# A change to a kernel

A Trainium2 kernel in raw Bass. Each change is traced through the code before it is run; then its result is given, and at the end why.

## The inputs

From the reference program:

~~~python
kernel_name = 'mk_decoder_postln_d1_seqx_r4_9a6dfa'
~~~

The reference program's inputs, by name, type and shape:

~~~text
x: float32 [16, 256, 512]
ctx_2048: float32 [16, 256, 512]
L0_attn_Wq: float32 [512, 512]
L0_attn_bq: float32 [512]
L0_attn_Bq: float32 [16, 512]
L0_attn_Aq: float32 [512, 16]
L0_attn_Wk: float32 [512, 512]
L0_attn_bk: float32 [512]
L0_attn_Bk: float32 [16, 512]
L0_attn_Ak: float32 [512, 16]
L0_attn_Wv: float32 [512, 512]
L0_attn_bv: float32 [512]
L0_attn_Bv: float32 [16, 512]
L0_attn_Av: float32 [512, 16]
L0_attn_Wo: float32 [512, 512]
L0_attn_bo: float32 [512]
L0_attn_Bo: float32 [16, 512]
L0_attn_Ao: float32 [512, 16]
L0_xattn_decay: float32 [1, 16, 1]
L0_ffn_w1: float32 [2048, 512]
L0_ffn_b1: float32 [2048]
L0_ffn_ln_g: float32 [2048]
L0_ffn_ln_b: float32 [2048]
L0_ffn_w2: float32 [512, 2048]
L0_ffn_b2: float32 [512]
~~~

## The kernel

This version passes the check below. Parts that the changes do not touch are left out, as marked.

~~~python
from contextlib import ExitStack
import numpy as np
import concourse.bass as bass
from concourse import mybir
F32 = mybir.dt.float32
F32R = mybir.dt.float32r
BF16 = mybir.dt.bfloat16
FP8 = mybir.dt.float8e4
ACT = mybir.ActivationFunctionType
ALU = mybir.AluOpType
AX_X = mybir.AxisListType.X
P = 128
NB = 16
T = 256
NT = T // P
D = 512
KC = D // P
HEADS = 16
HD = D // HEADS
GH = P // HD
NG = HEADS // GH
RANK = 16
LORA_SCALE = 8.0 / RANK
SM_SCALE = float(HD) ** -0.5
INNER = 2048
FC = INNER // P
FW = 512
NF = INNER // FW
# ... lines 29 to 33 left out
VAR_LIMIT = float(np.finfo(np.float32).max) / D * SCAN_SCALE * SCAN_SCALE
ROUND = 12582912.0
NPART = 3
NROW = NPART * NPART
NROWS = 3
LAST_LAG = 3
def decoder_kernel(nc, x, xT, ctxT, W, Bm, At, bq, bk, bv, bo, decay, w1T, b1, ln_g, ln_b, w2T, b2, out):
    b1_scratch = nc.dram_tensor("b1_scratch", (NPART, INNER), BF16, kind="Internal").ap()
    with ExitStack() as ctx:
        def sb(name, shape, dt):
            return ctx.enter_context(nc.sbuf_tensor(name, shape, dt))
        w_hi = {n: sb(f"w{n}_hi", [P, KC, D], F32R) for n in "qkvo"}
        w_lo = {n: sb(f"w{n}_lo", [P, KC, D], F32R) for n in "qkvo"}
        w1 = sb("w1", [P, KC, INNER], FP8)
        w2 = sb("w2", [P, FC, D], FP8)
        g_tile = sb("g_tile", [P, INNER], F32)
        b_tile = sb("b_tile", [P, INNER], F32)
        b1_rows = sb("b1_rows", [NROW, INNER], BF16)
        bo_tile = sb("bo_tile", [P, D], F32)
        b2_tile = sb("b2_tile", [P, D], F32)
        ident = sb("ident", [P, P], F32)
        ident_bf = sb("ident_bf", [P, P], BF16)
        bias_qk = sb("bias_qk", [P, 2, KC], F32)
        bv_col = sb("bv_col", [P, KC], F32)
        decay_col = sb("decay_col", [P, KC], F32)
        ones = sb("ones", [P, HD], F32)
        neg_half = sb("neg_half", [P, 1], F32)
        neg_round = sb("neg_round", [P, 1], F32)
        w_abs = sb("w_abs", [P, 8], F32)
        w_sum = sb("w_sum", [P, 2], F32)
        w_mean = sb("w_mean", [P, 2], F32)
        w_scale = sb("w_scale", [P, 2], F32)
        xT_in = sb("xT_in", [P, KC, T], F32)
        xT_hi = sb("xT_hi", [P, KC, T], F32R)
        xT_lo = sb("xT_lo", [P, KC, T], F32R)
        qk_parts = [sb(f"qk_parts{i}", [P, 4, T], F32R) for i in range(2)]
        v_sb = [sb(f"v_sb{i}", [P, NT, D], F32) for i in range(2)]
        neg_max = sb("neg_max", [P, GH, NT], F32)
        shift = sb("shift", [P, NT, GH, HD], F32R)
        shift_rows = sb("shift_rows", [P, T], F32R)
        ones_r = sb("ones_r", [P, P], F32R)
        probs = sb("probs", [P, NT, GH, T], F32)
        attn = sb("attn", [P, T], F32)
        attn_hi = sb("attn_hi", [P, KC, T], F32R)
        attn_lo = sb("attn_lo", [P, KC, T], F32R)
        rows = [sb(f"rows{i}", [P, NT, D], F32) for i in range(NROWS)]
        ctx_sb = sb("ctx_sb", [P, KC, T], F32)
# ... lines 81 to 84 left out
        x_round = sb("x_round", [P, D], F32)
        x_q = sb("x_q", [P, NT, D], BF16)
        inv_parts = sb("inv_parts", [P, NT, NROW + 1], BF16)
        xqT = sb("xqT", [P, NT, KC, P], BF16)
        invT = sb("invT", [NROW, NT, P], BF16)
        h = [sb(f"h{i}", [P, INNER], F32) for i in range(2 * NT)]
        hq = sb("hq", [P, INNER], BF16)
        hqT = sb("hqT", [P, FC, P], BF16)
        junk = sb("junk", [P, INNER], BF16)
        junk_x = sb("junk_x", [P, D], BF16)
        fz = sb("fz", [P, NT, 12], F32)
        fs = sb("fs", [P, NT, 8], F32)
        wave = ctx.enter_context(nc.psum_tensor("wave", [P, GH, FW], F32))
        bank = [wave[:, i, :] for i in range(GH)]
        bank += [ctx.enter_context(nc.psum_tensor(f"bank{i}", [P, FW], F32))[:, :] for i in range(GH, 8)]
# ... lines 100 to 103 left out
        u_const = sem("u_const")
        u_gain = sem("u_gain")
        u_w = {n: sem(f"u_w{n}") for n in "qkvo"}
        u_lora = sem("u_lora")
# ... lines 108 to 111 left out
        u_lo = sem("u_lo")
        u_fold = sem("u_fold")
        u_bo = sem("u_bo")
        u_b1 = sem("u_b1")
        u_b1_out = sem("u_b1_out")
        u_b1_in = sem("u_b1_in")
        u_ffw = [sem(f"u_ffw{i}") for i in range(2 * NT)]
        u_abs = sem("u_abs")
        u_tot = sem("u_tot")
        u_scale = sem("u_scale")
        u_mul = sem("u_mul")
        u_tern = sem("u_tern")
        PE, AC, DV, PO, SP = "pe", "act", "dve", "pool", "sp"
        table = [
# ... lines 126 to 128 left out
            (AC, "probs_ready", 8), (AC, "v_stored", 2), (AC, "x_hi", 1), (AC, "qk_hi", 8),
# ... lines 130 to 133 left out
            (DV, "qk_lo", 8), (DV, "max_done", 4), (DV, "shift_split", 8), (DV, "attn_done", 8),
            (DV, "scan_done", 5), (DV, "ln1", 8), (DV, "ln2", 10), (DV, "x_quant", 16),
# ... lines 136 to 140 left out
            (SP, "xT_loaded", 16), (SP, "x_loaded", 16), (SP, "ctx_loaded", 16), (SP, "out_stored", 32),
        ]
        per = {n: k for _, n, k in table}
        S = {n: sem(n) for _, n, _ in table}
        def wait(eng, name, b, k):
            if b * per[name] + k > 0:
                eng.wait_ge(S[name], b * per[name] + k)
# ... lines 148 to 156 left out
        users = [("y", 0, 3, "ln3", 1), ("o", 0, 1, "ln1", 1), ("o", 1, 1, "ln1", 4),
                 ("h", 2, 3, "hqT_stored", 3), ("h", 3, 3, "hqT_stored", 4), ("y", 1, 3, "ln3", 5),
                 ("r", 0, 1, "ln2", 1), ("r", 1, 1, "ln2", 4), ("v", 0, -1, "v_stored", 1),
                 ("v", 1, -1, "v_stored", 2), ("x", 0, 1, "xqT_stored", 2), ("x", 1, 1, "xqT_stored", 4),
                 ("h", 0, 2, "hqT_stored", 1), ("h", 1, 2, "hqT_stored", 2)]
        users += [("f", u, 1, "silu_done", u + 1) for u in range(8)]
        bank_no = {u[:2]: 6 + i % 2 for i, u in enumerate(users)}
        def bank_of(name, index):
            return bank[bank_no[name, index]]
        X_MAX, X_AX, X_INV, X_SC, X_MUL, X_DEQ, X_IDEQ, X_R1, X_R2, X_SS, X_MS, X_RMS = range(12)
        Z_MAX, Z_AX, Z_INV, Z_SC, Z_MUL, Z_DEQ, Z_RMS = range(7)
        H_SUM, H_NMEAN, H_VS, H_VE, H_RSTD, H_NB, H_ZSS, H_ZMS = range(8)
        def lora(m):
            t = (*rows, ctx_sb)[m][0:RANK, :, :].rearrange("p a b -> p (a b)")
            return t[:, 0:D], t[:, D:2 * D]
        staged = {n: h[i][:, :] for i, n in enumerate("qkvo")}
        def flat(t):
            return t.rearrange("p a b -> p (a b)")
        def merge_bank(m, kc):
            return bank[(4 if m == 1 else 0) + kc]
# ... lines 177 to 216 stand in the diff
                             x_q[:, 0, k * FC:(k + 1) * FC]).then_inc(u_b1_out, 16)
# ... lines 218 to 224 stand in the diff
            def load_ctx(b):
                wait(sp, "rT_ready", b - 1, 2)
                if b == 0:
                    sp.wait_ge(u_merge, 4)
                sp.dma_start(ctx_sb[:, :, :], ctxT[b]).then_inc(S["ctx_loaded"], 16)
            def load_rows(b):
                wait(sp, "out_stored", b - NROWS, 32)
                sp.dma_start(rows_of(b)[:, :, :],
                             x[b].rearrange("(q p) d -> p q d", p=P)).then_inc(S["x_loaded"], 16)
            def store_out(b, q):
                wait(sp, "ln3", b, 4 * (q + 1))
                sp.dma_start(out[b, q * P:(q + 1) * P, :], rows_of(b)[:, q, :]).then_inc(S["out_stored"], 16)
            def body(j):
                if alive(j, -1):
                    load_xT(j + 1)
                if alive(j, 3):
                    store_out(j - 3, 0)
# ... lines 242 to 249 stand in the diff
                    if alive(j, 3):
# ... lines 251 to 259 stand in the diff
        def _(po):
            po.memset(ident[:, :], 0.0).then_inc(u_pool, 1)
            po.memset(ones[:, :], 1.0).then_inc(u_pool, 1)
            po.memset(neg_half[:, :], -0.5).then_inc(u_pool, 1)
            po.memset(attn[:, :], 1.0).then_inc(u_pool, 1)
            po.memset(neg_round[:, :], -ROUND).then_inc(u_pool, 1)
            po.wait_ge(u_pool, 1)
            po.affine_select(out=ident[:, :], in_=ident[:, :], compare_op=ALU.not_equal, fill=1.0, base=0,
                             pattern=[[-1, P]], channel_multiplier=1).then_inc(u_pool, 1)
            po.wait_ge(u_pool, 6)
            po.tensor_copy(ident_bf[:, :], ident[:, :]).then_inc(u_pool, 1)
            po.tensor_copy(ones_r[:, :], attn[:, 0:P]).then_inc(u_pool, 1)
            po.wait_ge(u_pool, 8)
            po.memset(attn[:, :], 0.0).then_inc(u_pool, 1)
            po.wait_ge(u_pool, 9)
            po.tensor_copy(flat(shift[:, :, :, :].rearrange("p t j r -> p t (j r)")),
                           attn[:, :]).then_inc(u_pool, 1)
            def x_lo(b):
# ... lines 278 to 280 left out
                po.tensor_tensor(flat(xT_lo[:, :, :]), flat(xT_in[:, :, :]), flat(xT_hi[:, :, :].bitcast(F32)),
                                 ALU.subtract).then_inc(S["x_lo"], 1)
            def attn_split(b, c):
# ... lines 284 to 286 left out
                po.tensor_scalar(attn_hi[:, c, :], attn[:, :], 1.0, 0.0, ALU.mult,
                                 ALU.add).then_inc(S["attn_split"], 1)
# ... lines 289 to 291 left out
            def inverse_std(name, ln, b, q, k):
                wait(po, f"ln{ln}", b, k)
                r = rstd[:, ln - 1, q, :]
                po.tensor_scalar(r[:, 0:1], mean_var[:, ln - 1, q, 1:2], 1.0,
                                 SCAN_EPS if ln == 2 else EPS, ALU.mult, ALU.add).then_inc(S[name], 1)
                wait(po, name, b, 2 * q + 1)
                po.tensor_tensor(r[:, 1:2], r[:, 0:1], neg_half[:, :], ALU.pow).then_inc(S[name], 1)
            def res1(b):
                wait(po, "x_loaded", b, 16)
                for q in range(NT):
                    po.tensor_tensor(rows_of(b)[:, q, :], rows_of(b)[:, q, :], bo_tile[:, :],
                                     ALU.add).then_inc(S["res1"], 1)
            def res2(b):
                wait(po, "x_squared", b, 2)
                for q in range(NT):
                    wait(po, "x_quant", b, 13 + 2 * q)
                    po.tensor_tensor(rows_of(b)[:, q, :], rows_of(b)[:, q, :], b2_tile[:, :],
                                     ALU.add).then_inc(S["res2"], 1)
            def x_rms(b):
                wait(po, "x_squared", b, 2)
                wait(po, "x_quant", b - 1, 5)
                po.tensor_scalar(qx[:, X_MS, :], qx[:, X_SS, :], 1.0 / D, EPS, ALU.mult,
                                 ALU.add).then_inc(S["x_rms"], 1)
# ... lines 315 to 318 left out
            def neg_mean(b, q):
                wait(po, "gelu_done", b, q + 1)
                po.tensor_scalar(fs[:, q, H_NMEAN:H_NMEAN + 1], fs[:, q, H_SUM:H_SUM + 1], -1.0 / INNER, 0.0,
                                 ALU.mult, ALU.add).then_inc(S["h_stat"], 1)
            def h_rstd(b, q):
                f = fs[:, q, :]
                wait(po, "h_var", b, q + 1)
                po.tensor_scalar(f[:, H_VE:H_VE + 1], f[:, H_VS:H_VS + 1], 1.0 / INNER, EPS, ALU.mult,
                                 ALU.add).then_inc(S["h_stat"], 1)
# ... lines 328 to 331 left out
                po.tensor_tensor(f[:, H_NB:H_NB + 1], f[:, H_NMEAN:H_NMEAN + 1], f[:, H_RSTD:H_RSTD + 1],
                                 ALU.mult).then_inc(S["h_stat"], 1)
            def g_mul(b, q):
                wait(po, "h_normed", b, q + 1)
                po.tensor_tensor(h_of(b, q)[:, :], h_of(b, q)[:, :], g_tile[:, :], ALU.mult).then_inc(S["g_mul"], 1)
            def z_rms(b, q):
# ... lines 338 to 340 left out
                po.tensor_scalar(f[:, H_ZMS:H_ZMS + 1], f[:, H_ZSS:H_ZSS + 1], 1.0 / INNER, EPS, ALU.mult,
                                 ALU.add).then_inc(S["z_rms"], 1)
# ... lines 343 to 347 left out
            po.wait_ge(u_bo, 1)
            po.wait_ge(u_const, 16 * 10)
# ... lines 350 to 391 left out
        def _(ac):
            def weight_hi(m, n):
                ac.wait_ge(u_merged, KC * (m + 1))
                ac.activation(flat(w_hi[n][:, :, :]), staged[n], ACT.Identity).then_inc(u_hi, 1)
# ... lines 396 to 401 left out
            def x_hi(b):
                wait(ac, "xT_loaded", b, 16)
                wait(ac, "qk_ready", b - 1, 4)
                wait(ac, "v_ready", b - 1, 2)
                ac.activation(flat(xT_hi[:, :, :]), flat(xT_in[:, :, :]), ACT.Identity).then_inc(S["x_hi"], 1)
            def qk_hi(b, c):
                wait(ac, "qk_ready", b, c + 1)
                wait(ac, "shifted_ready", b, c - 1)
                for i in range(2):
                    ac.activation(qk_parts[c % 2][:, 1 + i, :], bank[5][:, i * T:(i + 1) * T], ACT.Identity,
                                  bias=bias_qk[:, i, c:c + 1]).then_inc(S["qk_hi"], 1)
            def shiftT(b, c):
                wait(ac, "shiftT_ready", b, c + 1)
                wait(ac, "shifted_ready", b, c)
                ac.activation(shift_rows[:, :], bank[0][:, 0:T], ACT.Identity).then_inc(S["shiftT_stored"], 1)
            def v_store(b, q):
                wait(ac, "pv_ready", b - 2, 4)
                wait(ac, "v_ready", b, q + 1)
                ac.activation(v_sb[b % 2][:, q, :], bank_of("v", q), ACT.Identity).then_inc(S["v_stored"], 1)
            def ctx_square(b):
                wait(ac, "ctx_loaded", b, 16)
                ac.activation(flat(ctx_sb[:, :, :]), flat(ctx_sb[:, :, :]), ACT.Square,
# ... lines 424 to 431 left out
            def xqT_store(b, q):
# ... lines 433 to 435 left out
                ac.activation(xqT[:, q, :, :].rearrange("p a b -> p (a b)"), t[:, 0:D],
                              ACT.Identity).then_inc(S["xqT_stored"], 1)
                ac.activation(invT[:, q, :], t[0:NROW, D:D + P], ACT.Identity).then_inc(S["xqT_stored"], 1)
# ... lines 439 to 467 left out
                else:
                    wait(ac, "z_squared", b, 1)
                ac.activation(junk[:, :], h_of(b, q)[:, :], ACT.Square,
                              accum_out=fs[:, q, H_ZSS:H_ZSS + 1]).then_inc(S["z_squared"], 1)
            def hqT_store(b, q):
                wait(ac, "y_ready", b, q)
                for half in range(2):
                    n = 2 * q + half
                    wait(ac, "hT_ready", b, n + 1)
                    ac.activation(hqT[:, half * 8:half * 8 + 8, :].rearrange("p a b -> p (a b)"),
                                  bank_of("h", n).bitcast(BF16), ACT.Identity).then_inc(S["hqT_stored"], 1)
            def ternary_store(n):
                dst = w1[:, n, :] if n < 4 else flat(w2[:, 4 * (n - 4):4 * (n - 3), :])
                ac.wait_ge(u_mul, 2 * n + 2)
                ac.activation(dst, h[n % 4][:, :], ACT.Identity, bias=neg_round[:, :],
                              saturate=False).then_inc(u_tern, 1)
            def weight_sums(n):
                ac.wait_ge(u_ffw[n % 4], 16 * (n // 4 + 1))
# ... lines 486 to 491 stand in the diff
            ac.wait_ge(u_const, 16 * 10)
            qk_hi(0, 0)
            qk_hi(0, 1)
            weight_hi(3, "o")
            v_store(0, 0)
            v_store(0, 1)
            shiftT(0, 0)
            def body(j):
                if alive(j, 0):
                    probs_of(j, 0)
                if alive(j, 2):
                    h_var(j - 2, 0)
                if alive(j, 0):
# ... lines 505 to 516 stand in the diff
                    qk_hi(j, 3)
                if alive(j, -1):
                    x_hi(j + 1)
                if alive(j, 3):
# ... lines 521 to 532 stand in the diff
                if alive(j, -1):
                    qk_hi(j + 1, 0)
                if alive(j, 2):
                    h_norm(j - 2, 1)
                if alive(j, -1):
# ... lines 538 to 549 stand in the diff
                if alive(j, -1):
                    v_store(j + 1, 1)
                if alive(j, 1):
                    x_square(j - 1)
                if alive(j, 0):
                    probs_of(j, 3)
                if alive(j, -1):
                    qk_hi(j + 1, 1)
                if alive(j, 2):
                    z_square(j - 2, 1)
                if alive(j, 1):
                    xqT_store(j - 1, 0)
# ... lines 562 to 573 stand in the diff
                if alive(j, -1):
                    shiftT(j + 1, 0)
                if alive(j, 1):
                    silu(j - 1, 1)
                    gelu(j - 1, 0)
                    gelu(j - 1, 1)
            batches(body)
        @block.vector
        def _(dv):
            def merge(m, n):
                dv.wait_ge(u_w[n], 16)
                dv.wait_ge(u_merge, m + 1)
                for kc in range(KC):
# ... lines 587 to 597 stand in the diff
                                 op=ALU.max, negate=True).then_inc(S["max_done"], 1)
            def shift_split(b, c):
                maxes = neg_max[:, :, :].rearrange("p j t -> p t j")
                wait(dv, "max_done", b, c + 1)
                wait(dv, "shiftT_ready", b, c)
                dv.tensor_copy(shift[:, :, :, 0], maxes).then_inc(S["shift_split"], 1)
                wait(dv, "shift_split", b, 2 * c + 1)
                dv.tensor_tensor(shift[:, :, :, 1], maxes, shift[:, :, :, 0].bitcast(F32),
                                 ALU.subtract).then_inc(S["shift_split"], 1)
            def qk_lo(b, c):
                wait(dv, "qk_hi", b, 2 * (c + 1))
                for i in range(2):
                    parts = qk_parts[c % 2]
                    dv.scalar_tensor_tensor(parts[:, 3 * i, :], bank[5][:, i * T:(i + 1) * T],
                                            bias_qk[:, i, c:c + 1], parts[:, 1 + i, :].bitcast(F32), ALU.add,
                                            ALU.subtract).then_inc(S["qk_lo"], 1)
            def attn_norm(b, c):
                wait(dv, "pv_ready", b, c + 1)
                wait(dv, "attn_done", b, 2 * c)
                wait(dv, "attn_split", b, 2 * c)
                dv.reciprocal(attn[:, :], bank[4][:, T:2 * T]).then_inc(S["attn_done"], 1)
                wait(dv, "attn_done", b, 2 * c + 1)
                dv.tensor_tensor(attn[:, :], bank[4][:, 0:T], attn[:, :], ALU.mult).then_inc(S["attn_done"], 1)
            def scan(b):
                wait(dv, "ctx_squared", b, 1)
                for c in range(KC):
                    dv.tensor_tensor_scan(ctx_sb[:, c, :], decay_col[:, c:c + 1].to_broadcast([P, T]),
                                          ctx_sb[:, c, :], 0.0, ALU.mult, ALU.add).then_inc(S["scan_done"], 1)
                wait(dv, "scan_done", b, KC)
                dv.tensor_scalar(flat(ctx_sb[:, :, :]), flat(ctx_sb[:, :, :]), STATE_MAX, -STATE_MAX, ALU.min,
# ... lines 628 to 634 left out
            def normalise(ln, b, q, x_rows):
                r = rstd[:, ln - 1, q, 1:2]
                wait(dv, f"rstd{ln}", b, 2 * (q + 1))
                if ln == 2:
                    dv.scalar_tensor_tensor(r, mean_var[:, ln - 1, q, 1:2], VAR_LIMIT, r, ALU.is_le,
                                            ALU.mult).then_inc(S["ln2"], 1)
                    wait(dv, "ln2", b, 7 + 2 * q)
                dv.tensor_scalar(x_rows[:, q, :], x_rows[:, q, :], mean_var[:, ln - 1, q, 0:1], r, ALU.subtract,
                                 ALU.mult).then_inc(S[f"ln{ln}"], 1)
            def layernorm1_sum(b, q):
                wait(dv, "o_ready", b, q + 1)
                wait(dv, "res1", b, q + 1)
                dv.tensor_tensor(rows_of(b)[:, q, :], bank_of("o", q), rows_of(b)[:, q, :],
                                 ALU.add).then_inc(S["ln1"], 1)
                statistics(1, b, q, 3 * q + 1, rows_of(b)[:, q, :])
            def layernorm2_sum(b, q):
                wait(dv, "rT_ready", b, q + 1)
                wait(dv, "ln1", b, 7 + q)
                dv.scalar_tensor_tensor(rows_of(b)[:, q, :], bank_of("r", q), SCAN_SCALE, rows_of(b)[:, q, :],
                                        ALU.add, ALU.mult).then_inc(S["ln2"], 1)
                statistics(2, b, q, 3 * q + 1, rows_of(b)[:, q, :])
            def quantise_x(b):
# ... lines 657 to 666 left out
                done(dv.tensor_reduce(f(X_MAX), rows_of(b)[:, :, :], axis=AX_X, op=ALU.max,
                                      apply_absolute_value=True))
                wait(dv, "x_rms", b, 2)
                done(dv.tensor_tensor(f(X_AX), f(X_MAX), f(X_RMS), ALU.mult))
                done(dv.tensor_scalar(f(X_INV), f(X_AX), 1e-5, 1.0 / QMAX, ALU.max, ALU.mult))
                done(dv.reciprocal(f(X_SC), f(X_INV)))
                done(dv.tensor_tensor(f(X_MUL), f(X_SC), f(X_RMS), ALU.mult))
                done(dv.tensor_scalar(f(X_DEQ), f(X_INV), w_mean[:, 0:1], None, ALU.mult))
                done(dv.reciprocal(f(X_IDEQ), f(X_DEQ)))
                left = f(X_IDEQ)
                for k in range(NPART):
                    part = inv_parts[:, :, NPART * k:NPART * (k + 1)]
                    done(dv.tensor_copy(part, left.unsqueeze(2).to_broadcast([P, NT, NPART])))
                    if k < NPART - 1:
                        rest = f((X_R1, X_R2)[k])
                        done(dv.tensor_tensor(rest, left, inv_parts[:, :, NPART * k], ALU.subtract))
                        left = rest
                for q in range(NT):
                    done(dv.tensor_scalar(x_round[:, :], rows_of(b)[:, q, :], qx[:, X_MUL, q:q + 1], ROUND,
                                          ALU.mult, ALU.add))
                    done(dv.tensor_scalar(x_q[:, q, :], x_round[:, :], ROUND + QMAX, ROUND, ALU.min, ALU.subtract))
            def z_add(b, q):
                wait(dv, "g_mul", b, q + 1)
                dv.tensor_tensor(h_of(b, q)[:, :], h_of(b, q)[:, :], b_tile[:, :], ALU.add).then_inc(S["z_added"], 1)
                wait(dv, "z_added", b, 2 * q + 1)
                dv.tensor_reduce(fz[:, q, Z_MAX:Z_MAX + 1], h_of(b, q)[:, :], axis=AX_X, op=ALU.max,
                                 apply_absolute_value=True).then_inc(S["z_added"], 1)
            def quantise_z(b, q):
# ... lines 695 to 700 left out
                    wait(dv, "z_quant", b, step[0])
                wait(dv, "z_added", b, 2 * (q + 1))
                wait(dv, "z_rms", b, 2 * (q + 1))
                done(dv.tensor_tensor(f(Z_AX), f(Z_MAX), f(Z_RMS), ALU.mult))
                done(dv.tensor_scalar(f(Z_INV), f(Z_AX), 1e-5, 1.0 / QMAX, ALU.max, ALU.mult))
                done(dv.reciprocal(f(Z_SC), f(Z_INV)))
                done(dv.tensor_tensor(f(Z_MUL), f(Z_SC), f(Z_RMS), ALU.mult))
                wait(dv, "ln3", b - 1, 4 * q + 1)
                done(dv.tensor_scalar(f(Z_DEQ), f(Z_INV), w_mean[:, 1:2], None, ALU.mult))
                wait(dv, "z_squared", b, q + 1)
                done(dv.tensor_scalar(h_of(b, q)[:, :], h_of(b, q)[:, :], f(Z_MUL), ROUND, ALU.mult, ALU.add))
                wait(dv, "hT_ready", b, 2 * q)
                done(dv.tensor_scalar(hq[:, :], h_of(b, q)[:, :], ROUND + QMAX, ROUND, ALU.min, ALU.subtract))
            def layernorm3_sum(b, q):
                wait(dv, "y_ready", b, q + 1)
                wait(dv, "res2", b, q + 1)
                dv.scalar_tensor_tensor(rows_of(b)[:, q, :], bank_of("y", q), fz[:, q, Z_DEQ:Z_DEQ + 1],
                                        rows_of(b)[:, q, :], ALU.mult, ALU.add).then_inc(S["ln3"], 1)
# ... lines 719 to 746 stand in the diff
            dv.wait_ge(u_b1, 1)
            dv.tensor_tensor(b1_r1, b1_col, b1_p[0], ALU.subtract).then_inc(u_b1, 1)
            dv.wait_ge(u_b1, 2)
            dv.tensor_copy(b1_p[1], b1_r1).then_inc(u_b1, 1)
            dv.wait_ge(u_b1, 3)
# ... lines 752 to 763 stand in the diff
                    qk_lo(j, 2)
                if alive(j, 1):
# ... lines 766 to 774 stand in the diff
                    attn_norm(j, 0)
                if alive(j, 1):
                    layernorm1_sum(j - 1, 1)
                if alive(j, 0):
                    qk_lo(j, 3)
# ... lines 780 to 788 stand in the diff
                    attn_norm(j, 1)
                if alive(j, 2):
                    z_add(j - 2, 0)
                if alive(j, 3):
                    layernorm3_sum(j - 3, 1)
                if alive(j, 1):
                    layernorm2_sum(j - 1, 0)
# ... lines 796 to 804 stand in the diff
                if alive(j, 3):
                    normalise(3, j - 3, 1, rows_of(j - 3))
                if alive(j, 0):
                    attn_norm(j, 2)
                if alive(j, 1):
                    normalise(2, j - 1, 0, rows_of(j - 1))
                    normalise(2, j - 1, 1, rows_of(j - 1))
                if alive(j, 2):
                    z_add(j - 2, 1)
# ... lines 814 to 822 stand in the diff
                if alive(j, 0):
                    attn_norm(j, 3)
                if alive(j, -1):
                    qk_lo(j + 1, 1)
                if alive(j, 2):
                    quantise_z(j - 2, 1)
                if alive(j, 0):
                    scan(j)
            batches(body)
        @block.tensor
        def _(pe):
            pe.wait_ge(u_lora, 16 * 8)
            def lora_product(m):
                lora_B, lora_A = lora(m)
                if m >= 2:
                    pe.wait_ge(u_merged, KC * m if m == 3 else KC)
                for kc in range(KC):
                    last = pe.matmul(merge_bank(m, kc)[:, :], lora_B[:, kc * P:(kc + 1) * P], lora_A,
# ... lines 841 to 844 left out
            def split_product(psum, terms):
                pairs = [p for lh, ll, rh, rl in terms for p in ((lh, rh), (lh, rl), (ll, rh))]
                for i, (lhsT, rhs) in enumerate(pairs):
                    last = pe.matmul(psum, lhsT, rhs, start=(i == 0), stop=(i == len(pairs) - 1))
                return last
            def qk(b, c):
                wait(pe, "x_lo", b, 1)
                wait(pe, "qk_lo", b, 2 * c)
                for i, n in enumerate("qk"):
                    last = split_product(
                        bank[5][:, i * T:(i + 1) * T],
                        [(w_hi[n][:, kc, c * P:(c + 1) * P], w_lo[n][:, kc, c * P:(c + 1) * P],
                          xT_hi[:, kc, :], xT_lo[:, kc, :]) for kc in range(KC)])
                last.then_inc(S["qk_ready"], 1)
            def scores(b, c):
                wait(pe, "qk_lo", b, 2 * (c + 1))
                wait(pe, "probs_ready", b, 2 * c)
                parts = qk_parts[c % 2]
                for qt in range(NT):
                    for i, (qp, kp) in enumerate(((0, 2), (1, 2), (1, 3))):
                        for head in range(GH):
                            at = slice(head * HD, (head + 1) * HD)
                            last = pe.matmul(bank[head][:, qt * T:(qt + 1) * T],
# ... lines 868 to 870 left out
            def shiftT(b, c):
                wait(pe, "shift_split", b, 2 * (c + 1))
                for qt in range(NT):
                    last = pe.transpose(bank[0][:, qt * P:(qt + 1) * P],
                                        shift[:, qt, :, :].rearrange("p j r -> p (j r)").bitcast(F32), ident[:, :])
                last.then_inc(S["shiftT_ready"], 1)
            def shifted(b, c):
                wait(pe, "shiftT_stored", b, c + 1)
                parts = qk_parts[c % 2]
                for kt in range(NT):
                    ks = slice(kt * P, (kt + 1) * P)
                    for i, (qp, kp) in enumerate(((0, 2), (1, 2), (1, 3), (None, None))):
                        for head in range(GH):
                            at = slice(head * HD, (head + 1) * HD)
                            keys = ones_r[at, :] if kp is None else parts[at, kp, ks]
                            queries = shift_rows[at, :] if qp is None else parts[at, qp, :]
                            last = pe.matmul(bank[head][:, kt * T:(kt + 1) * T], keys, queries,
                                             start=(i == 0), stop=(i == 3))
                last.then_inc(S["shifted_ready"], 1)
            def weighted(b, c):
                wait(pe, "attn_done", b, 2 * c)
                wait(pe, "v_stored", b, 2)
                wait(pe, "probs_ready", b, 2 * (c + 1))
                for kt in range(NT):
                    for i in range(GH):
                        ch = (GH * c + i) * HD
                        pe.matmul(bank[4][i * HD:(i + 1) * HD, 0:T], v_sb[b % 2][:, kt, ch:ch + HD], probs[:, kt, i, :],
                                  start=(kt == 0), stop=(kt == NT - 1))
                for kt in range(NT):
                    for i in range(GH):
                        last = pe.matmul(bank[4][i * HD:(i + 1) * HD, T:2 * T], ones[:, :], probs[:, kt, i, :],
                                         start=(kt == 0), stop=(kt == NT - 1))
                last.then_inc(S["pv_ready"], 1)
            def take(j, name, index, needs, b, k):
# ... lines 905 to 914 left out
                return bank[where]
            def v(j, q):
                p = take(j, "v", q, "x_lo", j + 1, 1)
                split_product(p[:, :], [(xT_hi[:, kc, q * P:(q + 1) * P], xT_lo[:, kc, q * P:(q + 1) * P],
                                         w_hi["v"][:, kc, :], w_lo["v"][:, kc, :])
                                        for kc in range(KC)]).then_inc(S["v_ready"], 1)
            def o(j, q):
                p = take(j, "o", q, "attn_split", j - 1, 8)
                split_product(p[:, :], [(attn_hi[:, kc, q * P:(q + 1) * P], attn_lo[:, kc, q * P:(q + 1) * P],
                                         w_hi["o"][:, kc, :], w_lo["o"][:, kc, :])
                                        for kc in range(KC)]).then_inc(S["o_ready"], 1)
            def r(j, q):
                p = take(j, "r", q, "scan_done", j - 1, 5)
                for kc in range(KC):
                    last = pe.transpose(p[:, kc * P:(kc + 1) * P], ctx_sb[:, kc, q * P:(q + 1) * P], ident[:, :])
                last.then_inc(S["rT_ready"], 1)
            def xq(j, q):
                p = take(j, "x", q, "x_quant", j - 1, 14 + 2 * q)[:, :].bitcast(BF16)
                for kc in range(KC):
                    pe.transpose(p[:, kc * P:(kc + 1) * P], x_q[:, q, kc * P:(kc + 1) * P], ident_bf[:, :])
                pe.transpose(p[0:NROW, D:D + P], inv_parts[:, q, 0:NROW], ident_bf[:, :]).then_inc(S["xT_ready"], 1)
            def f(j, u):
                q, n = divmod(u, NF)
                p = take(j, "f", u, "xqT_stored", j - 1, 2 * (q + 1))
                for kc in range(KC):
                    pe.matmul(p[:, :], xqT[:, q, kc, :], w1[:, kc, n * FW:(n + 1) * FW], start=(kc == 0), stop=False)
                pe.matmul(p[:, :], invT[:, q, :], b1_rows[:, n * FW:(n + 1) * FW], start=False,
                          stop=True).then_inc(S["f_ready"], 1)
            def hT(j, n):
                q = n // 2
                p = take(j, "h", n, "z_quant", j - 2 - q, 7 * (q + 1))[:, :].bitcast(BF16)
                for i in range(8):
                    k = 8 * (n % 2) + i
                    last = pe.transpose(p[:, i * P:(i + 1) * P], hq[:, k * P:(k + 1) * P], ident_bf[:, :])
                last.then_inc(S["hT_ready"], 1)
            def y(j, q):
                p = take(j, "y", q, "hqT_stored", j - 3, 2 * (q + 1))
# ... lines 952 to 957 stand in the diff
            lora_product(3)
            pe.wait_ge(u_const, 16 * 10)
            pe.wait_ge(u_merged, KC * 4)
            for kc in range(KC):
                last = pe.matmul(bank[4][:, :], bv_col[:, kc:kc + 1].to_broadcast([P, P]),
                                 staged["o"][:, kc * D:(kc + 1) * D], start=(kc == 0), stop=(kc == KC - 1))
            last.then_inc(u_fold, 1)
            pe.wait_ge(u_pool, 10)
            scores(0, 0)
            v(-1, 0)
            v(-1, 1)
            shiftT(0, 0)
            pe.wait_ge(u_bo, 1)
# ... lines 971 to 982 stand in the diff
                    o(j, 0)
                if alive(j, 0):
                    qk(j, 2)
                    scores(j, 1)
                    weighted(j, 0)
                if alive(j, 1):
                    o(j, 1)
                if alive(j, 0):
                    shiftT(j, 1)
                if alive(j, 3):
                    hT(j, 2)
                    hT(j, 3)
                if alive(j, 0):
                    shifted(j, 1)
# ... lines 997 to 1002 stand in the diff
                    shiftT(j, 2)
                if alive(j, 1):
                    r(j, 0)
                    r(j, 1)
                if alive(j, 0):
                    shifted(j, 2)
                if alive(j, -1):
                    qk(j + 1, 0)
                if alive(j, 0):
                    scores(j, 3)
                    weighted(j, 2)
                if alive(j, -1):
                    v(j, 0)
                if alive(j, 0):
                    shiftT(j, 3)
                if alive(j, -1):
                    v(j, 1)
                if alive(j, 0):
# ... lines 1021 to 1032 left out
                if j == 1:
                    pe.wait_ge(u_tern, 8)
                    pe.wait_ge(u_b1_in, 16 * NPART)
# ... lines 1036 to 1046 left out
def kernel(**inputs):
# ... lines 1048 to 1053 left out
    def channels_first(v):
        return v.reshape(NB, T, KC, P).transpose(0, 3, 2, 1)
    put("x", a["x"])
    put("xT", channels_first(a["x"]))
    put("ctxT", channels_first(a["ctx_2048"]))
    for n in "qkvo":
        put(f"W{n}", a[f"L0_attn_W{n}"].T.reshape(KC, P, D).transpose(1, 0, 2))
        put(f"B{n}", a[f"L0_attn_B{n}"])
        put(f"A{n}", a[f"L0_attn_A{n}"].T)
    for n in "qkv":
        put(f"b{n}", a[f"L0_attn_b{n}"].reshape(KC, P).T)
    put("bo", a["L0_attn_bo"].reshape(1, D))
    put("decay", a["L0_xattn_decay"].reshape(NG, GH).T)
    put("w1T", a["L0_ffn_w1"].T.reshape(KC, P, INNER).transpose(1, 0, 2))
    put("w2T", a["L0_ffn_w2"].T.reshape(FC, P, D).transpose(1, 0, 2))
    put("b1", a["L0_ffn_b1"].reshape(P, FC))
    put("ln_g", a["L0_ffn_ln_g"].reshape(1, INNER))
    put("ln_b", a["L0_ffn_ln_b"].reshape(1, INNER))
    put("b2", a["L0_ffn_b2"].reshape(1, D))
# ... lines 1073 to 1075 left out
    out = nc.dram_tensor("out", (NB, T, D), F32, kind="ExternalOutput").ap()
    decoder_kernel(nc, ap["x"], ap["xT"], ap["ctxT"], {n: ap[f"W{n}"] for n in "qkvo"},
                   {n: ap[f"B{n}"] for n in "qkvo"}, {n: ap[f"A{n}"] for n in "qkvo"},
                   ap["bq"], ap["bk"], ap["bv"], ap["bo"], ap["decay"], ap["w1T"], ap["b1"],
                   ap["ln_g"], ap["ln_b"], ap["w2T"], ap["b2"], out)
    res = run_bass_kernel_spmd(nc, [arrays], core_ids=[0])
    return res.results[0]["out"]
~~~

## The check

Each version is built for the chip and then run in the instruction-level simulator with its race detector on. The run must end, and the outputs must be finite and agree with the reference within bounds. A version can fail by a data race, a semaphore race, a deadlock, NaN or inf, wrong values, a read of memory that it has not written, or a refusal by the build. The simulator fills memory that was never written with NaN and refuses most reads of bytes that still belong to an earlier tile.

## Change 1, to the kernel above

~~~diff
--- before.py
+++ after.py
@@ -177,40 +177,19 @@
         block = ctx.enter_context(nc.Block())
         @block.sync
         def _(sp):
-            for m, n in enumerate("qkvo"):
+            for n in "qkvo":
                 sp.dma_start(staged[n], flat(W[n])).then_inc(u_w[n], 16)
-                if n == "q":
-                    for r in range(4):
-                        lora_B, lora_A = lora(r)
-                        sp.dma_start(lora_B, Bm["qkvo"[r]]).then_inc(u_lora, 16)
-                        sp.dma_start(lora_A, At["qkvo"[r]]).then_inc(u_lora, 16)
-                    sp.dma_start(xT_in[:, :, :], xT[0]).then_inc(S["xT_loaded"], 16)
-                    sp.dma_start(bias_qk[:, 0, :], bq).then_inc(u_const, 16)
-                    sp.dma_start(bias_qk[:, 1, :], bk).then_inc(u_const, 16)
-                    sp.dma_start(bv_col[:, :], bv).then_inc(u_const, 16)
-                    for r in range(GH):
-                        sp.dma_start(decay_col[r * HD:(r + 1) * HD, :],
-                                     decay[r:r + 1, :].to_broadcast([HD, KC])).then_inc(u_const, 16)
-                    sp.dma_start(bo_tile[:, :], bo.to_broadcast([P, D])).then_inc(u_const, 16)
-                    sp.dma_start(b2_tile[:, :], b2.to_broadcast([P, D])).then_inc(u_const, 16)
-                    sp.dma_start(x_round[:, 0:FC], b1).then_inc(u_const, 16)
-            def ffn_chunk(i):
-                n = i % 8
-                src = w1T[:, n, :] if n < 4 else flat(w2T[:, 4 * (n - 4):4 * (n - 3), :])
-                if i < 3:
-                    sp.wait_ge(u_lo, i + 1)
-                elif i == 3:
-                    sp.wait_ge(u_lo, 4)
-                    sp.wait_ge(u_bo, 1)
-                elif i < 12:
-                    sp.wait_ge(u_abs, i - 3)
-                else:
-                    sp.wait_ge(u_tern, i - 11)
-                sp.dma_start(h[i % 4][:, :], src).then_inc(u_ffw[i % 4], 16)
+            sp.dma_start(bias_qk[:, 0, :], bq).then_inc(u_const, 16)
+            sp.dma_start(bias_qk[:, 1, :], bk).then_inc(u_const, 16)
+            sp.dma_start(bv_col[:, :], bv).then_inc(u_const, 16)
+            for r in range(GH):
+                sp.dma_start(decay_col[r * HD:(r + 1) * HD, :],
+                             decay[r:r + 1, :].to_broadcast([HD, KC])).then_inc(u_const, 16)
+            sp.dma_start(bo_tile[:, :], bo.to_broadcast([P, D])).then_inc(u_const, 16)
+            sp.dma_start(b2_tile[:, :], b2.to_broadcast([P, D])).then_inc(u_const, 16)
+            sp.dma_start(x_round[:, 0:FC], b1).then_inc(u_const, 16)
             sp.dma_start(g_tile[:, :], ln_g.to_broadcast([P, INNER])).then_inc(u_gain, 16)
             sp.dma_start(b_tile[:, :], ln_b.to_broadcast([P, INNER])).then_inc(u_gain, 16)
-            for i in range(3):
-                ffn_chunk(i)
             sp.wait_ge(u_b1, 5)
             for k in range(NPART):
                 sp.dma_start(b1_scratch[k].rearrange("(p f) -> p f", p=P),
@@ -218,7 +197,18 @@
             sp.wait_ge(u_b1_out, 16 * NPART)
             for k in range(NPART):
                 sp.dma_start(b1_rows[k * NPART:(k + 1) * NPART, :], b1_scratch).then_inc(u_b1_in, 16)
-            ffn_chunk(3)
+            def ffn_chunk(n):
+                src = w1T[:, n, :] if n < 4 else flat(w2T[:, 4 * (n - 4):4 * (n - 3), :])
+                if n < 3:
+                    sp.wait_ge(u_lo, n + 1)
+                elif n == 3:
+                    sp.wait_ge(u_lo, 4)
+                    sp.wait_ge(u_bo, 1)
+                else:
+                    sp.wait_ge(u_tern, n - 3)
+                sp.dma_start(h[n % 4][:, :], src).then_inc(u_ffw[n % 4], 16)
+            for n in range(4):
+                ffn_chunk(n)
             def load_xT(b):
                 wait(sp, "x_lo", b - 1, 1)
                 sp.dma_start(xT_in[:, :, :], xT[b]).then_inc(S["xT_loaded"], 16)
@@ -242,8 +232,8 @@
                 if j == 0:
                     load_ctx(0)
                     load_rows(0)
-                    for i in range(4, 12):
-                        ffn_chunk(i)
+                    for n in range(4, 8):
+                        ffn_chunk(n)
                 else:
                     if alive(j, 0):
                         load_ctx(j)
@@ -251,9 +241,6 @@
                         store_out(j - 3, 1)
                     if alive(j, 0):
                         load_rows(j)
-                if j == 1:
-                    for i in range(12, 16):
-                        ffn_chunk(i)
             batches(body)
             wait(sp, "out_stored", NB - 1, 32)
         @block.gpsimd
@@ -486,6 +473,11 @@
                 if n:
                     ac.wait_ge(u_abs, n)
                 ac.activation(junk[:, :], h[n % 4][:, :], ACT.Abs, accum_out=w_abs[:, n:n + 1]).then_inc(u_abs, 1)
+            for r in range(4):
+                lora_B, lora_A = lora(r)
+                ac.dma_start(lora_B, Bm["qkvo"[r]]).then_inc(u_lora, 16)
+                ac.dma_start(lora_A, At["qkvo"[r]]).then_inc(u_lora, 16)
+            ac.dma_start(xT_in[:, :, :], xT[0]).then_inc(S["xT_loaded"], 16)
             x_hi(0)
             for m, n in enumerate("qkv"):
                 weight_hi(m, n)
@@ -505,12 +497,9 @@
                     qk_hi(j, 2)
                 if alive(j, 2):
                     h_norm(j - 2, 0)
-                if j == 0:
-                    weight_sums(0)
-                    weight_sums(1)
-                if j == 1:
-                    ternary_store(0)
-                    ternary_store(1)
+                if j < 2:
+                    weight_sums(4 * j + 0)
+                    weight_sums(4 * j + 1)
                 if alive(j, 0):
                     shiftT(j, 1)
                     probs_of(j, 1)
@@ -521,12 +510,9 @@
                     hqT_store(j - 3, 1)
                 if alive(j, 2):
                     h_var(j - 2, 1)
-                if j == 0:
-                    weight_sums(2)
-                    weight_sums(3)
-                if j == 1:
-                    ternary_store(2)
-                    ternary_store(3)
+                if j < 2:
+                    weight_sums(4 * j + 2)
+                    weight_sums(4 * j + 3)
                 if alive(j, 0):
                     shiftT(j, 2)
                     probs_of(j, 2)
@@ -538,12 +524,9 @@
                     v_store(j + 1, 0)
                 if alive(j, 2):
                     z_square(j - 2, 0)
-                if j == 0:
-                    weight_sums(4)
-                    weight_sums(5)
-                if j == 1:
-                    ternary_store(4)
-                    ternary_store(5)
+                if j < 2:
+                    ternary_store(4 * j + 0)
+                    ternary_store(4 * j + 1)
                 if alive(j, 0):
                     shiftT(j, 3)
                     ctx_square(j)
@@ -562,12 +545,10 @@
                     xqT_store(j - 1, 1)
                 if alive(j, 2):
                     hqT_store(j - 2, 0)
-                if j == 0:
-                    weight_sums(6)
-                    weight_sums(7)
+                if j < 2:
+                    ternary_store(4 * j + 2)
+                    ternary_store(4 * j + 3)
                 if j == 1:
-                    ternary_store(6)
-                    ternary_store(7)
                     ac.wait_ge(u_tern, 8)
                 if alive(j, 1):
                     silu(j - 1, 0)
@@ -587,11 +568,10 @@
                     w = staged[n][:, kc * D:(kc + 1) * D]
                     dv.scalar_tensor_tensor(w, merge_bank(m, kc)[:, :], LORA_SCALE, w, ALU.mult,
                                             ALU.add).then_inc(u_merged, 1)
+            def weight_lo(m, n):
                 dv.wait_ge(u_hi, m + 1)
                 dv.tensor_tensor(flat(w_lo[n][:, :, :]), staged[n], flat(w_hi[n][:, :, :].bitcast(F32)),
                                  ALU.subtract).then_inc(u_lo, 1)
-            for m, n in enumerate("qkv"):
-                merge(m, n)
             def maxima(b, c):
                 wait(dv, "scores_ready", b, c + 1)
                 dv.tensor_reduce(neg_max[:, :, :], wave[:, :, :].rearrange("p j (t k) -> p j t k", t=NT), axis=AX_X,
@@ -719,28 +699,22 @@
                 statistics(3, b, q, 4 * q + 1, rows_of(b)[:, q, :])
             def ternary(n):
                 w = h[n % 4][:, :]
-                dv.wait_ge(u_ffw[n % 4], 16 * (2 + n // 4 + 1))
-                dv.tensor_scalar(w, w, w_scale[:, n // 4:n // 4 + 1], ROUND, ALU.mult, ALU.add).then_inc(u_mul, 1)
+                g = n // 4
+                dv.tensor_scalar(w, w, w_scale[:, g:g + 1], ROUND, ALU.mult, ALU.add).then_inc(u_mul, 1)
                 dv.wait_ge(u_mul, 2 * n + 1)
                 dv.tensor_scalar(w, w, ROUND + 1.0, ROUND - 1.0, ALU.min, ALU.max).then_inc(u_mul, 1)
-            def weight_scales():
+            def weight_scale(g):
                 dv.wait_ge(u_gain, 16 * 2)
-                dv.wait_ge(u_abs, 8)
-                dv.tensor_reduce(w_sum[:, :], w_abs[:, :].rearrange("p (a b) -> p a b", a=2), axis=AX_X,
+                dv.wait_ge(u_abs, 4 * (g + 1))
+                dv.tensor_reduce(w_sum[:, g:g + 1], w_abs[:, 4 * g:4 * g + 4], axis=AX_X,
                                  op=ALU.add).then_inc(u_scale, 1)
-                dv.wait_ge(u_tot, 1)
-                dv.tensor_scalar(w_mean[:, :], bank[6][:, 0:2], 1.0 / (D * INNER), 1e-5, ALU.mult,
+                dv.wait_ge(u_tot, g + 1)
+                dv.tensor_scalar(w_mean[:, g:g + 1], bank[7][:, 0:1], 1.0 / (D * INNER), 1e-5, ALU.mult,
                                  ALU.max).then_inc(u_scale, 1)
-                dv.wait_ge(u_scale, 2)
-                dv.reciprocal(w_scale[:, :], w_mean[:, :]).then_inc(u_scale, 1)
-                dv.wait_ge(u_scale, 3)
-                dv.wait_ge(u_b1_out, 16 * NPART)
-            qk_lo(0, 0)
-            qk_lo(0, 1)
-            merge(3, "o")
+                dv.wait_ge(u_scale, 3 * g + 2)
+                dv.reciprocal(w_scale[:, g:g + 1], w_mean[:, g:g + 1]).then_inc(u_scale, 1)
+                dv.wait_ge(u_scale, 3 * (g + 1))
             dv.wait_ge(u_const, 16 * 10)
-            dv.wait_ge(u_fold, 1)
-            dv.tensor_tensor(bo_tile[:, :], bank[4][:, :], bo_tile[:, :], ALU.add).then_inc(u_bo, 1)
             b1_col, b1_r1, b1_r2 = (x_round[:, k * FC:(k + 1) * FC] for k in range(3))
             b1_p = [x_q[:, 0, k * FC:(k + 1) * FC] for k in range(3)]
             dv.tensor_copy(b1_p[0], b1_col).then_inc(u_b1, 1)
@@ -752,12 +726,22 @@
             dv.tensor_tensor(b1_r2, b1_r1, b1_p[1], ALU.subtract).then_inc(u_b1, 1)
             dv.wait_ge(u_b1, 4)
             dv.tensor_copy(b1_p[2], b1_r2).then_inc(u_b1, 1)
+            merge(0, "q")
+            merge(1, "k")
+            weight_lo(0, "q")
+            weight_lo(1, "k")
+            merge(2, "v")
+            qk_lo(0, 0)
+            weight_lo(2, "v")
+            merge(3, "o")
+            qk_lo(0, 1)
+            weight_lo(3, "o")
+            dv.wait_ge(u_fold, 1)
+            dv.tensor_tensor(bo_tile[:, :], bank[4][:, :], bo_tile[:, :], ALU.add).then_inc(u_bo, 1)
             dv.wait_ge(u_pool, 10)
             maxima(0, 0)
             shift_split(0, 0)
             def body(j):
-                if j == 1:
-                    weight_scales()
                 if alive(j, 3):
                     layernorm3_sum(j - 3, 0)
                 if alive(j, 0):
@@ -766,9 +750,6 @@
                     layernorm1_sum(j - 1, 0)
                 if alive(j, 3):
                     normalise(3, j - 3, 0, rows_of(j - 3))
-                if j == 1:
-                    ternary(0)
-                    ternary(1)
                 if alive(j, 0):
                     maxima(j, 1)
                     shift_split(j, 1)
@@ -780,9 +761,6 @@
                 if alive(j, 1):
                     normalise(1, j - 1, 0, rows_of(j - 1))
                     normalise(1, j - 1, 1, rows_of(j - 1))
-                if j == 1:
-                    ternary(2)
-                    ternary(3)
                 if alive(j, 0):
                     maxima(j, 2)
                     shift_split(j, 2)
@@ -796,9 +774,10 @@
                     layernorm2_sum(j - 1, 1)
                 if alive(j, -1):
                     qk_lo(j + 1, 0)
-                if j == 1:
-                    ternary(4)
-                    ternary(5)
+                if j < 2:
+                    weight_scale(j)
+                    ternary(4 * j)
+                    ternary(4 * j + 1)
                 if alive(j, 0):
                     maxima(j, 3)
                     shift_split(j, 3)
@@ -814,9 +793,9 @@
                     quantise_z(j - 2, 0)
                 if alive(j, 1):
                     quantise_x(j - 1)
-                if j == 1:
-                    ternary(6)
-                    ternary(7)
+                if j < 2:
+                    ternary(4 * j + 2)
+                    ternary(4 * j + 3)
                 if alive(j, -1):
                     maxima(j + 1, 0)
                     shift_split(j + 1, 0)
@@ -952,6 +931,15 @@
                 for k in range(FC):
                     last = pe.matmul(p[:, :], hqT[:, k, :], w2[:, k, :], start=(k == 0), stop=(k == FC - 1))
                 last.then_inc(S["y_ready"], 1)
+            def weight_total(g):
+                pe.wait_ge(u_scale, 3 * g + 1)
+                if g == 0:
+                    wait(pe, "v_stored", 0, 2)
+                else:
+                    wait(pe, "ln1", 0, 1)
+                pe.matmul(bank[7][:, 0:1], ones[:, 0:1].to_broadcast([P, P]), w_sum[:, g:g + 1], start=True,
+                          stop=True).then_inc(u_tot, 1)
+                pe.wait_ge(u_scale, 3 * g + 2)
             pe.wait_ge(u_lo, 2)
             qk(0, 0)
             qk(0, 1)
@@ -971,12 +959,6 @@
             pe.wait_ge(u_lo, 4)
             shifted(0, 0)
             def body(j):
-                if j == 1:
-                    pe.wait_ge(u_scale, 1)
-                    wait(pe, "v_stored", 1, 2)
-                    pe.matmul(bank[6][:, 0:2], ones[:, 0:1].to_broadcast([P, P]), w_sum[:, :], start=True,
-                              stop=True).then_inc(u_tot, 1)
-                    pe.wait_ge(u_scale, 2)
                 if alive(j, 3):
                     y(j, 0)
                 if alive(j, 1):
@@ -997,6 +979,8 @@
                     qk(j, 3)
                     scores(j, 2)
                     weighted(j, 1)
+                if j < 2:
+                    weight_total(j)
                 if alive(j, 3):
                     y(j, 1)
                 if alive(j, 0):
~~~

### Trace

1. Hunks in order.
- SP setup: LoRA and `xT[0]` loads leave SP. The `b1` round trip now precedes all chunks. `ffn_chunk` covers 8 chunks instead of 16; chunks 4 to 7 wait `u_tern >= n - 3`.
- SP body: j == 0 loads chunks 4 to 7; the j == 1 loads go.
- ACT setup: 8 LoRA DMAs (`u_lora`) and `xT[0]` (`xT_loaded`) are issued from `ac`.
- ACT body: `weight_sums(4j..4j+3)`, then `ternary_store(4j..4j+3)`, for j = 0, 1.
- DVE: `merge` is split, giving `weight_lo`. `ternary` loses its `u_ffw` wait. `weight_scale(g)` reads `bank[7][:, 0:1]` and loses `wait_ge(u_b1_out, 48)`. The b1 split goes first. Scale and ternary run for j < 2.
- PE: `weight_total(g)` writes `bank[7][:, 0:1]` mid-body, replacing the `bank[6]` matmul at the start of j == 1.

2. ACT DMAs. The Trainium skill, "DMA: Bandwidth & Descriptors", lists ACT as an HWDGE issuer for plain copies without a cast. Sources and destinations are unchanged. PE waits `u_lora >= 128`, the full total of 8 DMAs, and `x_hi(0)` waits `xT_loaded >= 16`. `u_const` still counts 3 + 4 + 3 = 10 DMAs, matching 160.

3. Setup, is there a cycle? DVE runs `merge(0)`, `merge(1)`, then `weight_lo(0)` needs `u_hi >= 1`; ACT `weight_hi(0)` needs `u_merged >= 4`, already given. `u_lo` reaches 2, and PE runs `qk(0,0)`, then `qk(0,1)`, which waits `qk_lo >= 2`. `merge(2)` needs `u_merge >= 3`. Lines 841 to 844, which issue the first products, are left out; the old DVE order also ran `merge(2)` before `qk_lo(0,0)`, so the third product precedes `qk(0,1)`. `qk_lo(0,0)` needs `qk_hi >= 2`: ACT passes `weight_hi(2)` (`u_merged >= 12`, given) and does `qk_hi(0,0)`. PE `qk(0,1)` proceeds, then `lora_product(3)`. `merge(3)` gives `u_merged` 16, ACT does `qk_hi(0,1)` and `weight_hi(3)`, and DVE finishes through `u_bo`. No cycle.

4. Hazards in the new setup order. `merge_bank` for m = 0, 2, 3 is banks 0 to 3, guarded by `u_merged >= 4` and `>= 12`. m = 1 uses banks 4 to 7; `qk(0,0)` writes bank 5 after `u_lo >= 2`, which follows `u_hi >= 2` and so `u_merged >= 8`. Chunk 3 overwrites `h[3]` only after `u_lo >= 4` and `u_bo >= 1`, which cover the DVE, ACT and PE reads.

5. Removed `wait_ge(u_b1_out, 48)`: can `quantise_x(0)` overwrite `x_q` while the scratch DMAs read it? SP waits `u_b1_out >= 48` before `ffn_chunk(0)`. `weight_sums(0)` waits `u_ffw[0] >= 16`, and DVE `weight_scale(0)` waits `u_abs >= 4` in j = 0, ahead of `quantise_x(0)` in j = 1. The chain replaces the wait.

6. Removed `u_ffw` wait in `ternary`. `weight_scale(g)` waits `u_abs >= 4(g+1)`, so all four chunks landed and were read by ACT, and then `u_scale >= 3(g+1)` for `w_scale`. `u_scale` takes 3 increments per g: reduce 1, mean 2, reciprocal 3, then 4, 5, 6. PE waits 1 and 2, then 4 and 5; these agree. `ternary_store(n)` waits `u_mul >= 2n + 2`. Chunk 4 into `h[0]` waits `u_tern >= 1`, and `weight_sums(4)` waits `u_ffw[0] >= 32`; one DMA per semaphore is in flight at a time.

7. j = 0, deadlock? ACT: `weight_sums(0..3)`, `shiftT(0,2)`, `probs_of(0,2)`, `qk_hi(1,0)`, `v_store(1,0)`, `ternary_store(0)`. DVE: `maxima(0,2)`, `shift_split(0,2)`, `attn_norm(0,1)`, `qk_lo(1,0)`, `weight_scale(0)`. PE: `weighted(0,1)`, `weight_total(0)`, `shiftT(0,2)`, `shifted(0,2)`, `qk(1,0)`.
PE `weight_total(0)` begins with `pe.wait_ge(u_scale, 1)`. `u_scale` is incremented only in `weight_scale`, so DVE must first reach `weight_scale(0)`.

8. What precedes `weight_scale(0)` on DVE? The context lines read `if alive(j, -1): qk_lo(j + 1, 0)` and then `if j < 2: weight_scale(j)`. The definition of `alive` is left out; its uses (`load_xT(j + 1)`, `v(j, 0)`) mark batch j + 1, which exists at j = 0 with NB = 16. `qk_lo(1, 0)` does `wait(dv, "qk_hi", 1, 2)`, value 1·8 + 2 = 10. `wait` skips only non-positive values.

9. Who raises `qk_hi` to 10? Setup gives 4 (`qk_hi(0,0)`, `qk_hi(0,1)`), and `qk_hi(0,2)`, `qk_hi(0,3)` give 8. The values 9 and 10 come from `qk_hi(1, 0)`, which does `wait(ac, "qk_ready", 1, 1)`. The `per` entry of `qk_ready` is left out; `qk` increments once per call, four calls a batch, and `x_hi` waits `b - 1, 4`, so the value is 5.

10. Who raises `qk_ready` to 5? PE gives 2 in setup, then `qk(0,2)` and `qk(0,3)` give 4. The fifth is `qk(j + 1, 0)`. The hunk places `weight_total(j)` after `weighted(j, 1)` and before `y(j, 1)` and `shiftT(j, 2)`; `qk(j + 1, 0)` follows `shifted(j, 2)`, later in the same PE stream. The `wait_ge` holds every later PE instruction.

11. The cycle, with values. PE stops at `u_scale >= 1` with `u_scale` 0 and `qk_ready` 4. ACT cannot pass `qk_hi(1,0)`, needing 5; it stops even earlier at `shiftT(0,2)`, waiting `shiftT_ready >= 3`, which PE's `shiftT(0,2)` gives only after `weight_total(0)`. DVE stops at `qk_lo(1,0)` with `qk_hi` 8, below 10. No other engine increments these semaphores. The cycle holds on every schedule.

12. Is anything met before it? Up to that point j = 0 adds only `weight_sums(0..3)` as before, reading chunks 0 to 3 under `u_ffw`. The new matmul uses the operands of the old one with one column, an fp32 output in PSUM; `tensor_reduce` of `[P, 4]` into `[P, 1]` is legal on DVE. SP stops at `u_tern >= 1` without touching memory. Steps 2 to 6 found no unordered access in setup.

13. Remaining places. Bank 7 users are the odd entries: `o0`, `h3`, `y1`, `r1`, `v1`, `x1`, `h1`. For g = 0, `v_stored >= 2` covers the read of `v1`; for g = 1, `ln1 >= 1` covers the read of `o0`. PE then waits for the DVE read through `u_scale >= 3g + 2`. Neither is reached, because the matmul sits behind the blocked wait.

14. Forecast. The wait cycle of steps 7 to 11 is certain in trip j = 0: PE waits for DVE's `weight_scale(0)`, DVE waits for ACT's `qk_hi(1,0)`, and ACT waits for PE instructions that stand after `weight_total(0)`. No earlier fault was found, so the run is expected to end in deadlock.

Verdict before the run: it deadlocks (chance of passing: 2 in 100).

### Result

The version deadlocked.

~~~text
DeadlockException: Deadlock detected!
simulate(): machine quiescent with 13 timeline(s) still parked — deadlock:
  Core 0: DVE waits for ACT, ACT waits for PE, PE waits for DVE.
  Core 0: DVE is stuck at I-3768 (TensorScalarPtr, kernel.py:591): qk_hi (Sem141) is 8 and must be >= 10. ACT I-1765 (Activation, kernel.py:398) would add 1, but comes 6 instructions after I-1757, where ACT is stuck; 119 more instructions would add to it.
  Core 0: ACT is stuck at I-1757 (EventSemaphore, just before kernel.py:403): shiftT_ready (Sem130) is 2 and must be >= 3. PE I-7485 (Matmult, kernel.py:853) would add 1, but comes 4 instructions after I-7480, where PE is stuck; 61 more instructions would add to it.
  Core 0: PE is stuck at I-7480 (EventSemaph
~~~

## Trying a fix

Steps 7 to 11 found it: `qk_hi` 8 below 10, `shiftT_ready` 2 below 3; PE's line is cut. Trip 1 repeats it through `layernorm2_sum` and `r(1, q)`. DVE must reach `weight_scale(j)` earlier; moving PE's `weight_total` past `r(1, 1)` would need another bank 7 guard.

~~~diff
--- before.py
+++ after.py
@@ -766,4 +766,6 @@
                     shift_split(j, 2)
                     attn_norm(j, 1)
+                if j < 2:
+                    weight_scale(j)
                 if alive(j, 2):
                     z_add(j - 2, 0)
@@ -776,5 +778,4 @@
                     qk_lo(j + 1, 0)
                 if j < 2:
-                    weight_scale(j)
                     ternary(4 * j)
                     ternary(4 * j + 1)
~~~

After `attn_norm(j, 1)`, DVE needs only `u_abs` from sums 0 to 3 or 4 to 7, and ACT reaches those using PE work before `weight_total(j)`. PE then gets `u_scale` and goes on to `shiftT(j, 2)`, `r` and `qk(j + 1, 0)`. Counts and the bank 7 guards stay as they are. The risk is a fault in setup or a wait among left-out lines that the deadlock hid; the traced order shows none. Chance of passing: 86 in 100.

The patched version passed the check.

The pass confirms that moving `weight_scale(j)` on DVE cures the cycle in both trips; the patched version was not run on a chip. The whole change stays. The price is that `layernorm2_sum(0, q)` and `qk_lo(j + 1, 0)` now stand behind `weight_scale`'s waits. "DVE needs only `u_abs`" is false: `weight_scale` also waits `u_gain` >= 32 and, through PE, `u_tot` >= g + 1.

## Why change 1 failed

The rule, from the order of the printed lines: an engine runs its waits in program order, so no wait ahead of an increment may depend on work that stands behind the wait for that increment. Before the change, PE's wait for `u_scale` opened trip j = 1 and DVE's `weight_scales()` opened the same trip, so nothing of that trip stood between them. A chip would hang too (not run): the Trainium skill, "Debugging Trainium Hangs", names unsatisfiable semaphore waits as a cause of hangs.

The trace in hindsight. Steps 7 to 11 decided it, and the message bears them out; its line on PE is cut before the semaphore, so `u_scale` as PE's wait comes from the printed code and from "PE waits for DVE".

Step 13 is false in "Bank 7 users are the odd entries: `o0`, `h3`, `y1`, `r1`, `v1`, `x1`, `h1`": the odd entries of `users` are 1, 3, 5, 7, 9, 11, 13, 15, 17, 19, 21, so `h2` (entry 3) uses bank 7, `h3` (entry 4) uses bank 6, and `f` 1, 3, 5 and 7 also use bank 7.

Steps 3, 8 and 9 rested on left-out lines (the first LoRA products, `alive`, the `per` entry of `qk_ready`). The stop positions settle steps 3 and 8; the 5 of step 9 is not printed. The pass of the patched version shows no second fault behind the deadlock.

To carry over. When a blocking `wait_ge`, or the increment that it needs, is added or moved in raw Bass, list every wait that stands before the matching increment on the producing engine. Follow each back and check that none depends on an instruction placed after that `wait_ge`.
